# A change to a kernel

A Trainium2 kernel in raw Bass. Each change is traced through the code before it is run; then its result is given, and at the end why.

## The inputs

From the reference program:

~~~python
kernel_name = 'mk_adj_resnorm_d1_adj_r2_649efa'
_drawn_inputs = setup_inputs
def setup_inputs(seed: int=0):
    np.random.seed(seed)
    _w = jnp.asarray
    def _rec_inputs():
        import jax
        import jax.numpy as jnp
        _gk = jax.random.key(seed)
        x = -0.000929 + 1 * jax.random.normal(jax.random.fold_in(_gk, 1), (8192, 128), jnp.float32)
        _w = (1.0 + jnp.arange(8192, dtype=jnp.float32)) ** (-0.5)
        _w = _w / _w.mean()
        _pij = jnp.clip(0.00195312 * _w[:, None] * _w[None, :], 0.0, 1.0)
        _a = jax.random.uniform(jax.random.fold_in(_gk, 2), (8192, 8192)) < _pij
        _af = _a.astype(jnp.float32)
        adj = _af
        return (x, adj)
    x, adj = _rec_inputs()
    def _L0_gnn_setup():
        import jax, jax.numpy as jnp
        import numpy as np
        N, IN_DIM, OUT_DIM, HEADS = (2048, 128, 128, 4)
        D_K = OUT_DIM // HEADS
        NEG_SLOPE = 0.2
        key = jax.random.key(seed)
        k1, k2, k3, k4, k5 = jax.random.split(key, 5)
        H = jax.random.normal(k1, (N, IN_DIM), dtype=jnp.float32)
        A = jax.random.randint(k2, (N, N), 0, 2).astype(jnp.float32)
        W = jax.random.normal(k3, (OUT_DIM, IN_DIM), dtype=jnp.float32) * (1.0 / np.sqrt(IN_DIM))
        a_l = jax.random.normal(k4, (HEADS, D_K), dtype=jnp.float32) * 0.1
        a_r = jax.random.normal(k5, (HEADS, D_K), dtype=jnp.float32) * 0.1
        return {'H': H, 'A': A, 'W': W, 'a_l': a_l, 'a_r': a_r}
    _L0_gnn_all = _L0_gnn_setup()
    _L0_gnn_in = {k: v for k, v in _L0_gnn_all.items() if k in ('W', 'a_l', 'a_r')}
    del _L0_gnn_all
    return {'x': x, 'adj': adj, 'L0_gnn_W': _L0_gnn_in['W'], 'L0_gnn_a_l': _L0_gnn_in['a_l'], 'L0_gnn_a_r': _L0_gnn_in['a_r']}
def setup_inputs(seed=0):
    import zlib
    import numpy as np
    out = dict(_drawn_inputs(seed))
    spreads = {}
    factors = {}
    for name, (base, spread) in spreads.items():
        noise = np.random.default_rng([zlib.crc32(name.encode()), seed]).standard_normal(out[name].shape)
        drawn = base * np.exp(spread * noise) if base else spread * noise
        out[name] = jnp.asarray(drawn.astype(out[name].dtype))
    for name, factor in factors.items():
        out[name] = (out[name] * factor).astype(out[name].dtype)
    return out
~~~

## The kernel

This version passes the check below. Parts that the changes do not touch are left out, as marked.

~~~python
import numpy as np
import concourse.bass as bass
from concourse import mybir
from contextlib import ExitStack
def gat_kernel(nc, x, adj, W, a_l, a_r, out):
    fp32, bf16, fp8, i32 = mybir.dt.float32, mybir.dt.bfloat16, mybir.dt.float8e4, mybir.dt.int32
    ALU, ACT, AX = mybir.AluOpType, mybir.ActivationFunctionType, mybir.AxisListType
    P = 128
    N, D = x.shape
    H, DK = a_l.shape
    SLOPE, EPS = 0.2, 1e-5
    NT = N // P
    SUB = 8
    CI = SUB * P
    NC = N // CI
    NP = 2
    HP = H // NP
    STEPS = NT // 2
    Q = NC * NP * STEPS
    E = DK + 1
    S3 = 3 * E
    ITEMS = 2 * HP * SUB
    PB = 512 // S3
# ... lines 24 to 37 stand in the diff
    BIG = 2.0 ** 100
    BYTES = (0x30, 0x38, 0x38, 0x08)
# ... lines 40 to 56 stand in the diff
    ON_VECTOR = [0]
    for q in range(Q):
        ON_VECTOR.append(ON_VECTOR[q] + (on_scalar(q) < 4))
    COMPARES = [(i, h) for i in range(2) for h in range(HP)]
    ctx = ExitStack()
    with ctx:
        def sb(name, shape, dt):
            return ctx.enter_context(nc.sbuf_tensor(name, shape, dt))
        def sem(name):
            return ctx.enter_context(nc.semaphore(name))
        l_dram = nc.dram_tensor("l_scratch", [NC, H * SUB, P], fp32, kind="Internal").ap()
        v_dram = nc.dram_tensor("v_scratch", [NP, P, NT, VW], bf16, kind="Internal").ap()
        acache = sb("acache", [P, RING, CI], fp8)
        abuf = sb("abuf", [P, 2, SUB, JB * P], fp32)
        lrow = sb("lrow", [P, NP, HP, CI], fp32)
        bmask = sb("bmask", [P, 4, HP, 2, CI], fp8)
        cmask = sb("cmask", [P, 2, HP, 2, CI], fp8)
        vring = sb("vring", [P, 4, 2, VW], bf16)
        rtab = sb("rtab", [P, NT, 2 * H], fp32)
        uu = sb("uu", [P, NC, 2, H, SUB], fp32)
        identf = sb("identf", [P, P], fp32)
        pack = sb("pack", [P, P // 4], bf16)
        diag = sb("diag", [P, P // 4], i32)
        w_nat = sb("w_nat", [P, P], fp32)
        w_t = sb("w_t", [P, WH], fp32)
        acol = sb("acol", [P, 2], fp32)
        ablk = sb("ablk", [P, 2 * H], fp32)
        vt = sb("vt", [P, VS, G, 2 * HP, S3], bf16)
        acc = sb("acc", [P, ITEMS, E], fp32)
        dn = sb("dn", [P, ITEMS], fp32)
        den = sb("den", [P, ITEMS // 2], fp32)
        rden = sb("rden", [P, ITEMS // 2], fp32)
        wgt = sb("wgt", [P, ITEMS], fp32)
        st = sb("st", [P, SUB, 6], fp32)
        mv = sb("mv", [P, SUB, 2], fp32)
        epsc = sb("epsc", [P, 2 * SUB], fp32)
        vrs = sb("vrs", [P, SUB], fp32)
        nmr = sb("nmr", [P, SUB], fp32)
# ... lines 95 to 120 stand in the diff
        um = crow[:, 2 * NT * H:4 * NT * H].rearrange("p (b c h j) -> p b c h j", b=2, h=H, j=SUB)
        lcols = crow[:, 4 * NT * H:5 * NT * H]
        l_t = crow[:, 5 * NT * H:6 * NT * H].rearrange("p (a n) -> p a n", n=P)
        psum = ctx.enter_context(nc.psum_tensor("psum", [P, BANKS, 512], fp32))
# ... lines 125 to 137 stand in the diff
        v_in = [sem(f"v_in{k}") for k in range(4)]
        lrow_in, cmp_act, cmp_dve = [sem("lrow_in0"), sem("lrow_in1")], sem("cmp_act"), sem("cmp_dve")
        b_ready, c_ready, half_done, mm_done, bank_free = (sem(s) for s in ("b_ready", "c_ready", "half_done", "mm_done", "bank_free"))
        dn_step, pm_done, ov_done, mn_done, em_done = (sem(s) for s in ("dn_step", "pm_done", "ov_done", "mn_done", "em_done"))
        xr_in, z_done, o_done, st_done, mv_ready = (sem(s) for s in ("xr_in", "z_done", "o_done", "st_done", "mv_ready"))
        var_done, vrs_done, nmr_done, y_ready, y_stored = (sem(s) for s in ("var_done", "vrs_done", "nmr_done", "y_ready", "y_stored"))
        block = ctx.enter_context(nc.Block())
        def wait(eng, s, value):
            if not (isinstance(value, int) and value <= 0):
                eng.wait_ge(s, value)
        @block.sync
        def _(sp):
            def load_block(n):
                c, jb = n // BLOCKS, n % BLOCKS
                wait(sp, tr_done, JB // 2 * (n - 1))
                for half in range(2):
                    rows = adj[c * CI + half * CI // 2:c * CI + (half + 1) * CI // 2, jb * JB * P:(jb + 1) * JB * P]
                    sp.dma_start(abuf[:, n % 2, half * SUB // 2:(half + 1) * SUB // 2],
                                 rows.rearrange("(j p) m -> p j m", p=P)).then_inc(a_loaded[n % 2], 16)
            def load_lrow(c, p):
# ... lines 158 to 171 stand in the diff
                sp.wait_ge(v_lo, n + 1)
                sp.dma_start(v_dram[p, :, G * g:G * g + G], vt[:, n % VS].rearrange("q t i e -> q t (i e)")).then_inc(v_out[n % VS], 16)
            def as_bytes(rows, c, s):
                return rows[c * CI:(c + 1) * CI, :].rearrange("(j s w) d -> s w j d", s=4, w=P // 4)[s]
            def load_xr(c):
                wait(sp, z_done, c)
                if c == 0:
                    sp.wait_ge(v_lo, NP * NG)
                for s in range(4):
                    sp.dma_start(xr[s::4], as_bytes(x, c, s)).then_inc(xr_in, 16)
            def store_y(c):
                sp.wait_ge(y_ready, SUB * (c + 1))
                for s in range(4):
                    sp.dma_start(as_bytes(out, c, s), yout[s::4]).then_inc(y_stored, 16)
            sp.dma_start(w_nat[:, :], W[:, :]).then_inc(w_in, 16)
# ... lines 187 to 211 stand in the diff
                    loaded += 1
                turned += len(TURNED[q])
                if s == 3 and p == 1 and c < NC - 1:
# ... lines 215 to 226 stand in the diff
        @block.tensor
# ... lines 228 to 262 stand in the diff
                    pe.wait_ge(a_loaded[buf], 32 * (r // 4 + 1))
                wait(pe, evac_done, r)
                for i in range(2):
                    at = (2 * r + i) % JB
                    for j in range(SUB):
                        block_hi = abuf[:, buf, j, at * P:(at + 1) * P].bitcast(bf16)[:, 1::2]
                        last = nc.tensor.matmul(trp[:, i, j * P // 4:(j + 1) * P // 4], block_hi, pack[:, :], start=True, stop=True)
                last.then_inc(tr_done, 1)
            def step(q):
                c, p, s = WHERE[q]
                w = c * NP + p
                def product(mask, item, i, h, b, j):
                    bank, at = item // PB, item % PB
                    opening = s == 0 and i == 0 and at == 0
                    if opening:
# ... lines 278 to 285 stand in the diff
                        for j in range(SUB):
                            last = product(bmask[:, q % 4, h], h * SUB + j, i, h, 0, j)
                last.then_inc(half_done, 1)
                for r in TURNED[q]:
                    turn_pair(r)
                pe.wait_ge(c_ready, q + 1)
                for i in range(2):
                    for h in range(HP):
# ... lines 294 to 319 stand in the diff
                nc.scalar.copy(acache[:, at:at + 2].rearrange("p t n -> p (t n)").bitcast(i32),
                               trp.rearrange("p i n -> p (i n)")).then_inc(evac_done, 1)
            def part(n, e, src, done):
                dst = vt[:, n % VS].rearrange("p t i e -> p (t i) e")
                nc.scalar.copy(dst[:, :, e:e + E], src).then_inc(done, 1)
            def highest(n):
# ... lines 326 to 346 stand in the diff
                    last = nc.scalar.activation(bmask[:, q % 4, h, i], lrow[:, p, h], ACT.Relu,
                                                bias=rtab[:, t, H + hh:H + hh + 1], scale=BIG, saturate=False)
                last.then_inc(cmp_act, 1)
            def elu_exp(w):
                c, p = w // NP, w % NP
                mine = slice(p * HP * DK, (p + 1) * HP * DK)
                act.wait_ge(mn_done, w + 1)
                wait(act, y_stored, 4 * 16 * c)
# ... lines 355 to 358 left out
                    nc.scalar.activation(yout[:, j], zz[:, j], ACT.Identity, bias=nmr[:, j:j + 1],
                                         scale=vrs[:, j:j + 1]).then_inc(y_ready, 1)
            act.wait_ge(um_done, 1)
            for b in range(2):
# ... lines 363 to 368 stand in the diff
                    compare(q + 2)
# ... lines 370 to 380 stand in the diff
            elu_exp(NC * NP - 1)
            normalise(NC - 1, range(SUB))
        @block.vector
        def _(dve):
            dve.wait_ge(consts_zero, 1)
            dve.wait_ge(a_in, 32)
# ... lines 387 to 414 stand in the diff
            r_top = rmax.rearrange("p (o h) -> p o h", o=1).to_broadcast([P, NT, H])
# ... lines 416 to 465 stand in the diff
                at = (c * NT + 2 * s) % RING
                pair = words(acache[:, at:at + 2].rearrange("p t n -> p (t n)"))
                return pair.rearrange("p (o n) -> p o n", o=1).to_broadcast([P, HP, 2 * CI // 4])
            def mask_words(mask):
                return words(mask.rearrange("p h i n -> p h (i n)"))
            def add_diagonal(c, half):
                n = c * NT + SUB * c + 4 * half
                dve.wait_ge(evac_done, n // 2 + 2)
                row = words(acache.rearrange("p t n -> p (t n)"))
                at = (n % RING * CI + 4 * half * P) // 4
                loops = bass.AP(row.tensor, row.offset + at, [row.ap[0], [(CI + P) // 4, 4], [1, P // 4]])
                nc.vector.tensor_tensor(loops, loops, diag.rearrange("p (o n) -> p o n", o=1).to_broadcast([P, 4, P // 4]),
# ... lines 478 to 485 stand in the diff
                for i, h in COMPARES[on_scalar(q):]:
                    t, hh = 2 * s + i, p * HP + h
                    last = nc.vector.tensor_scalar(bmask[:, q % 4, h, i], lrow[:, p, h], rtab[:, t, hh:hh + 1], None,
                                                   ALU.is_ge, saturate=False)
                last.then_inc(cmp_dve, 1)
            def mask_b(q):
                c, p, s = WHERE[q]
                dve.wait_ge(evac_done, STEPS * c + s + 1)
                dve.wait_ge(cmp_act, q + 1)
                wait(dve, cmp_dve, ON_VECTOR[q + 1])
                if s >= 4 * c or p > 0:
                    dve.wait_ge(diag_done, 2 * c + (2 if p > 0 or s >= 4 * c + 2 else 1))
                m = mask_words(bmask[:, q % 4])
                nc.vector.tensor_tensor(m, m, adj_words(c, s), ALU.bitwise_and).then_inc(b_ready, 1)
            def mask_c(q):
# ... lines 501 to 506 stand in the diff
                for b in banks:
                    n = min(PB, ITEMS - b * PB)
                    nc.vector.tensor_reduce(acc[:, b * PB:b * PB + n],
                                            psum[:, b, 0:n * S3].rearrange("p (i s e) -> p i e s", s=3, e=E),
                                            AX.X, ALU.add).then_inc(bank_free, 1)
            def take_first_sums(w):
                dve.wait_ge(half_done, STEPS * (w + 1))
                add_parts(range(FIRST_BANKS))
            def take_last_sums(w):
                dve.wait_ge(mm_done, STEPS * (w + 1))
                add_parts(range(FIRST_BANKS, BANKS))
            def weights(w, part):
# ... lines 519 to 522 left out
                if part == 0:
                    dve.wait_ge(bank_free, BANKS * (w + 1))
                    if w == 0:
                        dve.wait_ge(uu_done, 2)
                    nc.vector.tensor_tensor(halves(dn[:, :]), acc[:, :, DK].rearrange("p (b i) -> p b i", b=2), u_c, ALU.mult).then_inc(dn_step, 1)
                if part == 1:
                    dve.wait_ge(dn_step, 4 * w + 1)
                    nc.vector.tensor_tensor(den[:, :], dn[:, 0:ITEMS // 2], dn[:, ITEMS // 2:ITEMS], ALU.add).then_inc(dn_step, 1)
# ... lines 531 to 553 left out
            def residual(c):
                dve.wait_ge(ov_done, NP * (c + 1))
                dve.wait_ge(xr_in, 4 * 16 * (c + 1))
                wait(dve, y_ready, SUB * c)
                nc.vector.scalar_tensor_tensor(zz[:, :], ov[:, :], 0.0, xr[:, :], ALU.max, ALU.add).then_inc(z_done, 1)
            def add_exp(c):
                dve.wait_ge(em_done, NP * (c + 1))
                dve.wait_ge(z_done, c + 1)
                nc.vector.scalar_tensor_tensor(zz[:, :], em[:, :], -1.0, zz[:, :], ALU.add, ALU.add).then_inc(o_done, 1)
            def statistics(c):
                dve.wait_ge(o_done, c + 1)
                for j in range(SUB):
                    last = nc.vector.bn_stats(st[:, j], zz[:, j])
                last.then_inc(st_done, 1)
            def moments(c):
                dve.wait_ge(st_done, c + 1)
                for j in range(SUB):
                    last = nc.vector.bn_aggr(mv[:, j], st[:, j])
                last.then_inc(mv_ready, 1)
# ... lines 573 to 581 stand in the diff
                mask_b(q)
                if s == 1 and w > 0:
# ... lines 584 to 614 stand in the diff
                        residual(c - 1)
                    if s == 6:
                        add_exp(c - 1)
                    if s == 7:
# ... lines 619 to 623 left out
            w = NC * NP - 1
            take_first_sums(w)
            take_last_sums(w)
            for part in range(4):
                weights(w, part)
# ... lines 629 to 631 left out
            residual(NC - 1)
            add_exp(NC - 1)
            statistics(NC - 1)
            moments(NC - 1)
            mean_part(NC - 1)
        @block.gpsimd
# ... lines 638 to 651 stand in the diff
                pool.wait_ge(var_done, c + 1)
                wait(pool, y_ready, SUB * c)
                nc.gpsimd.tensor_tensor(vrs[:, :], vrs[:, :], epsc[:, SUB:2 * SUB], ALU.pow).then_inc(vrs_done, 1)
_INS = ['x', 'adj', 'L0_gnn_W', 'L0_gnn_a_l', 'L0_gnn_a_r']
_OUTS = [((8192, 128), 'float32')]
def kernel(**inputs):
# ... lines 658 to 663 left out
    for name in _INS:
        a = _np.ascontiguousarray(inputs[name])
        arrays[f"in_{name}_dram"] = a
        args.append(nc.dram_tensor(f"in_{name}_dram", a.shape, _mybir.dt.from_np(a.dtype), kind="ExternalInput").ap())
    for i, (shape, dtype) in enumerate(_OUTS):
        dt = _mybir.dt.from_np(_np.dtype(dtype))
        args.append(nc.dram_tensor(f"out_{i}_dram", shape, dt, kind="ExternalOutput").ap())
# ... lines 671 to 674 left out
~~~

## The check

Each version is built for the chip and then run in the instruction-level simulator with its race detector on. The run must end, and the outputs must be finite and agree with the reference within bounds. A version can fail by a data race, a semaphore race, a deadlock, NaN or inf, wrong values, a read of memory that it has not written, or a refusal by the build. The simulator fills memory that was never written with NaN and refuses most reads of bytes that still belong to an earlier tile. The race detector takes semaphore waits and drains, with what follows from them, as order. Queue order serves between TensorE's matmuls and transposes, except in the row-tile case below; on another engine it does not order a compute instruction's write after an earlier compute instruction's read, whatever the distance. It also counts as data races, when nothing orders them, two engines on one PSUM bank and 32-partition quadrant, reads included; two matmuls from different row tiles of one tiling mode into one bank and quadrant; and two Pool instructions in which different Q7 cores both read or both write the same 16 partitions, the cores being counted from each operand's start partition. A wait on an engine's compute instruction covers its earlier compute instructions. Most reads of SBUF or PSUM bytes last written under another tensor's name are refused, padding included.

## Change 1, to the kernel above

~~~diff
--- before.py
+++ after.py
@@ -24,14 +24,16 @@
     BANKS = -(-ITEMS // PB)
     FIRST_BANKS = HP * SUB // PB
     VW = HP * 2 * S3
-    WH = H * E + 2 * H
+    WH = H * DK + 2 * H
+    WB = NT * HP * E
     JB = 4
     BLOCKS = NT // JB
     XG = NT // 4
     G = 8
     NG = NT // G
     EVERY_STEPS = STEPS // NG
-    AHEAD = 8
+    AHEAD = 4
+    XS = 8
     LEAD = 18
     RING = NT + 4
     VS = 3
@@ -40,17 +42,18 @@
     def step_no(c, p, s):
         return (c * NP + p) * STEPS + s
     def pairs_at(q):
-        if q < 24:
+        if q < STEPS + 2 - AHEAD:
             return [AHEAD + q]
-        if q % 2 or 26 < q < STEPS:
+        if q % 2 or q < STEPS:
             return []
-        r = (NT + q - 24) // 2 if q < STEPS else q // 2 + LEAD
-        return [r] if r < NC * STEPS else []
+        return [q // 2 + LEAD] if q // 2 + LEAD < NC * STEPS else []
     WHERE = [(c, p, s) for c in range(NC) for p in range(NP) for s in range(STEPS)]
     TURNED = [pairs_at(q) for q in range(Q)]
     assert [n for t in TURNED for n in t] == list(range(AHEAD, NC * STEPS))
     def on_scalar(q):
         c, p, s = WHERE[q]
+        if q < STEPS:
+            return 2 if s % 5 == 4 else 3
         if s in ((1, 3, 6, 8), (1, 3))[p]:
             return 4
         return 2 if s >= (9, 7)[p] and (s - (9, 7)[p]) % 4 == 0 else 3
@@ -95,26 +98,23 @@
         vv = sb("vv", [P, NT, H, 2], fp32)
         rmax1 = sb("rmax1", [P, H], fp32)
         rmax = sb("rmax", [P, H], fp32)
-        LATE = max(ITEMS * DK + 5 * SUB * D, (4 * G + NT) * HP * E)
+        VF = G * 2 * HP * E
+        LATE = max(ITEMS * DK + 5 * SUB * D, 2 * VF + WB)
         late = sb("late", [P, LATE], fp32)
         pm = late[:, 0:ITEMS * DK].rearrange("p (i d) -> p i d", d=DK)
         ov, mn, em, zz, xr = (late[:, ITEMS * DK + i * SUB * D:ITEMS * DK + (i + 1) * SUB * D].rearrange("p (j d) -> p j d", d=D)
                               for i in range(5))
         yout = em
-        VF = G * 2 * HP * E
-        WB = NT * HP * E
         whole = acache.rearrange("p t n -> p (t n)").bitcast(fp32)
-        wh = whole[:, (RING * CI) // 4 - NT * WH:].rearrange("p (t w) -> p t w", w=WH)
-        first = whole[:, (RING * CI) // 4 - NT * WH - 4 * VF:]
-        vf = [first[:, i * VF:(i + 1) * VF].rearrange("p (i e) -> p i e", e=E) for i in (0, 1)]
-        vr = [first[:, i * VF:(i + 1) * VF].rearrange("p (i e) -> p i e", e=E) for i in (2, 3)]
-        vf.append(late[:, 0:VF].rearrange("p (i e) -> p i e", e=E))
-        vr.append(late[:, VF:2 * VF].rearrange("p (i e) -> p i e", e=E))
-        wh_b = late[:, 2 * VF:2 * VF + WB].rearrange("p (t w) -> p t w", w=HP * E)
-        assert 2 * AHEAD * CI <= RING * CI - 4 * NT * WH - 16 * VF
+        x_t = whole[:, 4 * CI:4 * CI + N].rearrange("p (t n) -> p t n", n=P)
+        wh = [whole[:, RING * CI // 4 - WB:].rearrange("p (t w) -> p t w", w=HP * E),
+              late[:, 2 * VF:2 * VF + WB].rearrange("p (t w) -> p t w", w=HP * E)]
+        lrow_flat, acc_flat = lrow[:, 1].rearrange("p h n -> p (h n)"), acc.rearrange("p i e -> p (i e)")
+        vf = [lrow_flat[:, 0:VF].rearrange("p (i e) -> p i e", e=E), late[:, 0:VF].rearrange("p (i e) -> p i e", e=E)]
+        vr = [acc_flat.rearrange("p (i e) -> p i e", e=E), late[:, VF:2 * VF].rearrange("p (i e) -> p i e", e=E)]
+        assert VF == ITEMS * E and 4 * CI + N <= RING * CI // 4 - WB
         brow = bmask.rearrange("p s h i n -> p (s h i n)").bitcast(fp32)
-        xs = brow[:, 0:4 * 4 * P].rearrange("p (s j d) -> p s j d", s=4, d=P)
-        x_t = brow[:, 16 * P:24 * P].rearrange("p (s n) -> p s n", s=2)
+        xs = brow.rearrange("p (s j d) -> p s j d", s=XS, d=P)
         crow = cmask.rearrange("p s h i n -> p (s h i n)").bitcast(fp32)
         dr = crow[:, 0:NT * H].rearrange("p (t h) -> p t h", h=H)
         tl = crow[:, NT * H:2 * NT * H].rearrange("p (c h j) -> p c h j", h=H, j=SUB)
@@ -125,13 +125,14 @@
         trp = ctx.enter_context(nc.psum_tensor("trp", [P, 2, CI // 4], fp32))
         consts_zero, consts, w_in, a_in = sem("consts_zero"), sem("consts"), sem("w_in"), sem("a_in")
         w_tr, ablk_done, wa_done, wt_done = (sem(s) for s in ("w_tr", "ablk_done", "wa_done", "wt_done"))
-        x_in = [sem(f"x_in{s}") for s in range(4)]
-        x_tr, x_copied, wh_done, wh_copied = sem("x_tr"), sem("x_copied"), sem("wh_done"), sem("wh_copied")
+        x_in = [sem(f"x_in{s}") for s in range(XS)]
+        x_tr, wh_done, wh_copied = sem("x_tr"), sem("wh_done"), sem("wh_copied")
+        x_copied, lr_done, l_wide, l_wide_in = [sem("x_copied0"), sem("x_copied1")], sem("lr_done"), sem("l_wide"), sem("l_wide_in")
         rmax1_done, rmax_done, tab_step, um_done = sem("rmax1_done"), sem("rmax_done"), sem("tab_step"), sem("um_done")
         vv_done, uu_done, tl_done = sem("vv_done"), sem("uu_done"), sem("tl_done")
         l_tr, l_copied, l_stored, l_back = sem("l_tr"), sem("l_copied"), sem("l_stored"), sem("l_back")
         v_prod, v_hi, v_rest, v_mid, v_lo = (sem(s) for s in ("v_prod", "v_hi", "v_rest", "v_mid", "v_lo"))
-        wh_ones, wh_moved = sem("wh_ones"), sem("wh_moved")
+        wh_ones = sem("wh_ones")
         v_out = [sem(f"v_out{k}") for k in range(VS)]
         a_loaded = [sem("a_loaded0"), sem("a_loaded1")]
         tr_done, evac_done, pack_made, diag_done = sem("tr_done"), sem("evac_done"), sem("pack_made"), sem("diag_done")
@@ -158,14 +159,18 @@
                 if c > 0:
                     sp.wait_ge(cmp_act, step_no(c - 1, p, STEPS - 1) + 1)
                     sp.wait_ge(cmp_dve, ON_VECTOR[step_no(c - 1, p, STEPS - 1) + 1])
+                else:
+                    sp.wait_ge(l_stored, 16)
+                    sp.wait_ge(v_hi, NG)
+                    sp.wait_ge(v_rest, NG)
                 src = l_dram[c:c + 1, p * HP * SUB:(p + 1) * HP * SUB].rearrange("o i n -> o (i n)").to_broadcast([P, HP * CI])
                 sp.dma_start(lrow[:, p].rearrange("q h n -> q (h n)"), src).then_inc(lrow_in[p], 16)
             def load_v(q):
                 c, p, s = WHERE[q]
-                wait(sp, mm_done, q - 3)
-                if c == 0 and s % EVERY_STEPS == 0:
-                    n = p * NG + s // EVERY_STEPS
-                    sp.wait_ge(v_out[n % VS], 16 * (n // VS + 1))
+                sp.wait_ge(mm_done, q - 3)
+                if q == NP * STEPS:
+                    for n in range(NP * NG - VS, NP * NG):
+                        sp.wait_ge(v_out[n % VS], 16 * (n // VS + 1))
                 sp.dma_start(vring[:, q % 4], v_dram[p, :, 2 * s:2 * s + 2]).then_inc(v_in[q % 4], 16)
             def store_v(n):
                 p, g = n // NG, n % NG
@@ -187,25 +192,18 @@
             sp.dma_start(acol[:, 0:1], a_l.rearrange("h (k o) -> (h k) o", o=1)).then_inc(a_in, 16)
             sp.dma_start(acol[:, 1:2], a_r.rearrange("h (k o) -> (h k) o", o=1)).then_inc(a_in, 16)
             for g in range(XG):
-                wait(sp, x_tr, g - 3)
-                sp.dma_start(xs[:, g % 4], x[g * 4 * P:(g + 1) * 4 * P, :].rearrange("(j p) d -> p j d", p=P)).then_inc(x_in[g % 4], 16)
+                wait(sp, x_tr, g - XS + 1)
+                sp.dma_start(xs[:, g % XS], x[g * 4 * P:(g + 1) * 4 * P, :].rearrange("(j p) d -> p j d", p=P)).then_inc(x_in[g % XS], 16)
             load_block(0)
             load_block(1)
             sp.wait_ge(l_copied, 1)
             sp.dma_start(l_dram.rearrange("(a c) i p -> (c i) a p", a=2), l_t[:, :]).then_inc(l_stored, 16)
-            sp.wait_ge(l_stored, 16)
-            load_lrow(0, 0)
-            load_lrow(0, 1)
-            for g in range(NG):
-                if g in (1, 3, 5, 7):
-                    load_block({1: 2, 3: 3, 5: 4, 7: 5}[g])
-                store_v(g)
-            for q in range(3):
-                load_v(q)
-            loaded, turned = 6, AHEAD
+            loaded, turned = 2, AHEAD
             for q in range(Q):
                 c, p, s = WHERE[q]
-                if q + 3 < Q:
+                if c == 0 and s % EVERY_STEPS == 1:
+                    store_v(q // EVERY_STEPS)
+                if NP * STEPS <= q + 3 < Q:
                     load_v(q + 3)
                 while loaded < NC * BLOCKS and JB // 2 * (loaded - 1) <= turned:
                     load_block(loaded)
@@ -215,12 +213,13 @@
                     load_lrow(c + 1, 0)
                 if s == 3 and p == 0 and c > 0:
                     load_lrow(c, 1)
-                if q < STEPS + 1 and s % EVERY_STEPS == 0 and q > 0:
-                    store_v(NG + q // EVERY_STEPS - 1)
-                if s == 16 and p == (0 if c else 1):
-                    if c > 0:
-                        store_y(c - 1)
+                if s == 26 and q < STEPS:
+                    load_lrow(0, 1)
+                if c > 0 and p == 0 and s == 16:
+                    store_y(c - 1)
                     load_xr(c)
+                if s == 30 and q > STEPS and c == 0:
+                    load_xr(0)
             assert loaded == NC * BLOCKS
             store_y(NC - 1)
             sp.wait_ge(y_stored, 4 * 16 * NC)
@@ -228,35 +227,41 @@
         def _(pe):
             pe.wait_ge(consts, 1)
             pe.wait_ge(w_in, 16)
-            nc.tensor.transpose(psum[:, BANKS - 1, 0:P], w_nat[:, :], identf[:, :]).then_inc(w_tr, 1)
+            nc.tensor.transpose(psum[:, 6, 0:P], w_nat[:, :], identf[:, :]).then_inc(w_tr, 1)
             pe.wait_ge(ablk_done, 1)
-            nc.tensor.matmul(psum[:, BANKS - 2, 0:2 * H], w_nat[:, :], ablk[:, :], start=True, stop=True).then_inc(wa_done, 1)
+            nc.tensor.matmul(psum[:, 5, 0:2 * H], w_nat[:, :], ablk[:, :], start=True, stop=True).then_inc(wa_done, 1)
             pe.wait_ge(wt_done, 2)
+            def scores(g):
+                pe.wait_ge(x_copied[g % 2], g // 2 + 1)
+                for tile in range(4 * g, 4 * g + 4):
+                    last = nc.tensor.matmul(psum[:, 6, 2 * H * tile:2 * H * tile + 2 * H], x_t[:, tile], w_t[:, H * DK:WH],
+                                            start=(tile == 0), stop=True, skip_group_check=True)
+                if g == XG - 1:
+                    last.then_inc(lr_done, 1)
+            def wide_rows():
+                for h in range(HP):
+                    column = w_t[:, H * DK + h:H * DK + h + 1].to_broadcast([P, P])
+                    for half in range(2):
+                        rows = x_t[:, 4 * half:4 * half + 4].rearrange("d t (s w) -> d t w s", s=4)
+                        nc.tensor.matmul(psum[:, 2 + 2 * h + half, :], column, rows, start=True, stop=True).then_inc(l_wide, 1)
             def project(g):
-                pe.wait_ge(x_copied, g + 1)
-                wait(pe, wh_copied, 2 * (g - 1))
+                wait(pe, wh_copied, 4 * (g - 1))
                 for j in range(4):
-                    last = nc.tensor.matmul(psum[:, 2 + 2 * (g % 2) + j // 2, (j % 2) * WH:(j % 2 + 1) * WH],
-                                            x_t[:, g % 2, j * P:(j + 1) * P], w_t[:, :], start=(j % 2 == 0), stop=True,
-                                            skip_group_check=True)
+                    last = nc.tensor.matmul(psum[:, 2 + 2 * (g % 2) + j // 2, (j % 2) * H * DK:(j % 2 + 1) * H * DK],
+                                            x_t[:, 4 * g + j], w_t[:, 0:H * DK], start=(j % 2 == 0), stop=True, skip_group_check=True)
                 last.then_inc(wh_done, 1)
             for g in range(XG):
-                pe.wait_ge(x_in[g % 4], 16 * (g // 4 + 1))
-                wait(pe, x_copied, g - 1)
+                pe.wait_ge(x_in[g % XS], 16 * (g // XS + 1))
+                wait(pe, x_copied[g % 2], g // 2)
                 for j in range(4):
-                    last = nc.tensor.transpose(psum[:, g % 2, j * P:(j + 1) * P], xs[:, g % 4, j], identf[:, :])
+                    last = nc.tensor.transpose(psum[:, g % 2, j * P:(j + 1) * P], xs[:, g % XS, j], identf[:, :])
                 last.then_inc(x_tr, 1)
                 if g > 0:
-                    project(g - 1)
-            project(XG - 1)
-            pe.wait_ge(tab_step, 1)
-            for a in range(2):
-                last = nc.tensor.transpose(psum[:, BANKS - 1, a * P:(a + 1) * P], lcols[:, a * P:(a + 1) * P], identf[:, :])
-            last.then_inc(l_tr, 1)
-            pe.wait_ge(l_copied, 1)
-            for a in range(2):
-                last = nc.tensor.transpose(psum[:, BANKS - 2, a * P:(a + 1) * P], l_t[:, a], identf[:, :])
-            last.then_inc(l_back, 1)
+                    scores(g - 1)
+                if g == 3:
+                    wide_rows()
+            scores(XG - 1)
+            pe.wait_ge(l_wide_in, 4)
             def turn_pair(r):
                 buf = r // 2 % 2
                 if r % 2 == 0:
@@ -278,8 +283,16 @@
                         wait(pe, bank_free, BANKS * (w - 1) + bank + 1)
                     col = (h * 2 + b) * S3
                     return nc.tensor.matmul(psum[:, bank, at * S3:(at + 1) * S3], mask[:, i, j * P:(j + 1) * P],
-                                            vring[:, q % 4, i, col:col + S3], start=opening, stop=True, skip_group_check=True)
-                pe.wait_ge(v_in[q % 4], 16 * (q // 4 + 1))
+                                            values(i, col), start=opening, stop=True, skip_group_check=True)
+                def values(i, col):
+                    if c == 0:
+                        n = q // EVERY_STEPS
+                        return vt[:, n % VS, 2 * (q % EVERY_STEPS) + i].rearrange("p k w -> p (k w)")[:, col:col + S3]
+                    return vring[:, q % 4, i, col:col + S3]
+                if c == 0:
+                    pe.wait_ge(v_lo, q // EVERY_STEPS + 1)
+                else:
+                    pe.wait_ge(v_in[q % 4], 16 * ((q - NP * STEPS) // 4 + 1))
                 pe.wait_ge(b_ready, q + 1)
                 for i in range(2):
                     for h in range(HP):
@@ -294,26 +307,61 @@
                         for j in range(SUB):
                             last = product(cmask[:, q % 2, h], (HP + h) * SUB + j, i, h, 1, j)
                 last.then_inc(mm_done, 1)
+            def turn_l():
+                pe.wait_ge(tab_step, 1)
+                for a in range(2):
+                    last = nc.tensor.transpose(psum[:, 0, a * P:(a + 1) * P], lcols[:, a * P:(a + 1) * P], identf[:, :])
+                last.then_inc(l_tr, 1)
+            def turn_l_back():
+                pe.wait_ge(l_copied, 1)
+                for a in range(2):
+                    last = nc.tensor.transpose(psum[:, 1, a * P:(a + 1) * P], l_t[:, a], identf[:, :])
+                last.then_inc(l_back, 1)
             pe.wait_ge(pack_made, 1)
-            for r in range(AHEAD):
+            for g in range(XG):
+                project(g)
+                if g == 1:
+                    turn_l()
+                if g == 4:
+                    turn_l_back()
+                if g in (6, 9):
+                    turn_pair(g // 3 - 2)
+            for r in range(2, AHEAD):
                 turn_pair(r)
-            pe.wait_ge(wh_copied, 2 * XG)
+            pe.wait_ge(wh_copied, 4 * XG)
             pe.wait_ge(tl_done, 1)
             for q in range(Q):
                 step(q)
         @block.scalar
         def _(act):
-            for g in range(XG):
+            for g in range(1, XG, 2):
+                act.wait_ge(x_tr, g + 1)
+                nc.scalar.copy(x_t[:, 4 * g:4 * g + 4].rearrange("p t n -> p (t n)"), psum[:, g % 2, :]).then_inc(x_copied[1], 1)
+                if g in (5, 7):
+                    for half in range(2):
+                        k = g - 5 + half
+                        act.wait_ge(l_wide, k + 1)
+                        nc.scalar.copy(lrow[:, 0, k // 2, half * CI // 2:(half + 1) * CI // 2], psum[:, 2 + k, :]).then_inc(l_wide_in, 1)
+            act.wait_ge(wh_ones, 2)
+            def copy_wh(g):
                 act.wait_ge(wh_done, g + 1)
                 for b in range(2):
-                    nc.scalar.copy(wh[:, 4 * g + 2 * b:4 * g + 2 * b + 2, :],
-                                   psum[:, 2 + 2 * (g % 2) + b, 0:2 * WH].rearrange("p (t w) -> p t w", w=WH)).then_inc(wh_copied, 1)
+                    both = psum[:, 2 + 2 * (g % 2) + b, 0:2 * H * DK].rearrange("p (t h d) -> p t h d", t=2, h=H)
+                    at = 4 * g + 2 * b
+                    for p in range(NP):
+                        nc.scalar.copy(wh[p][:, at:at + 2].rearrange("p t (h e) -> p t h e", e=E)[:, :, :, 0:DK],
+                                       both[:, :, p * HP:(p + 1) * HP]).then_inc(wh_copied, 1)
+            copy_wh(0)
+            copy_wh(1)
             act.wait_ge(tab_step, 3)
             for b, scale in enumerate((1.0, SLOPE)):
                 nc.scalar.activation(vv[:, :, :, b], dr[:, :, :], ACT.Exp, scale=scale).then_inc(vv_done, 1)
             def evacuate(r):
                 act.wait_ge(tr_done, r + 1)
-                if 2 * r >= RING:
+                if 2 * r < RING:
+                    last_group = ((r + 1) * 2 * CI // 4 - 1 - (RING * CI // 4 - WB)) // (G * HP * E)
+                    wait(act, v_prod, last_group + 1)
+                else:
                     before = r - RING // 2
                     act.wait_ge(c_ready, step_no(before // STEPS, 1, before % STEPS) + 1)
                 at = 2 * r % RING
@@ -326,21 +374,30 @@
                 act.wait_ge(v_prod, n + 1)
                 if n >= VS:
                     act.wait_ge(v_out[n % VS], 16 * (n // VS))
-                part(n, 0, vf[n % 2 if n < NG else 2], v_hi)
+                    act.wait_ge(mm_done, EVERY_STEPS * (n - VS + 1))
+                part(n, 0, vf[n // NG], v_hi)
             def middle(n):
                 act.wait_ge(v_rest, n + 1)
-                part(n, E, vr[n % 2 if n < NG else 2], v_mid)
-            for g in range(NG + 1):
-                if g < NG:
-                    highest(g)
-                if g > 0:
-                    middle(g - 1)
-                    if g - 1 < AHEAD:
-                        evacuate(g - 1)
+                part(n, E, vr[n // NG], v_mid)
+            copy_wh(2)
+            highest(0)
+            copy_wh(3)
+            copy_wh(4)
+            middle(0)
+            copy_wh(5)
+            copy_wh(6)
+            evacuate(0)
+            copy_wh(7)
+            copy_wh(8)
+            highest(1)
+            copy_wh(9)
+            evacuate(1)
+            for g in range(10, XG):
+                copy_wh(g)
             def compare(q):
                 c, p, s = WHERE[q]
-                if s == 0:
-                    act.wait_ge(lrow_in[p], 16 * (c + 1))
+                if s == 0 and (p > 0 or c > 0):
+                    act.wait_ge(lrow_in[p], 16 * (c + p))
                 wait(act, mm_done, q - 3)
                 for i, h in COMPARES[:on_scalar(q)]:
                     t, hh = 2 * s + i, p * HP + h
@@ -363,6 +420,8 @@
                 nc.scalar.activation(uu[:, :, b], um[:, b], ACT.Exp).then_inc(uu_done, 1)
             compare(0)
             compare(1)
+            for r in range(2, AHEAD):
+                evacuate(r)
             for q in range(Q):
                 c, p, s = WHERE[q]
                 if q + 2 < Q:
@@ -370,11 +429,11 @@
                 if q > 0:
                     for n in TURNED[q - 1]:
                         evacuate(n)
-                if q < STEPS and s % EVERY_STEPS == 1:
-                    highest(NG + s // EVERY_STEPS)
-                if q < STEPS and s % EVERY_STEPS == 3:
-                    middle(NG + s // EVERY_STEPS)
-                if s == 5 and q > STEPS:
+                if q % EVERY_STEPS == 1 and q // EVERY_STEPS + 1 < NP * NG:
+                    middle(q // EVERY_STEPS + 1)
+                if q % EVERY_STEPS == 3 and q // EVERY_STEPS + 2 < NP * NG:
+                    highest(q // EVERY_STEPS + 2)
+                if q > STEPS and s == (30 if c == 0 else 5):
                     elu_exp(c * NP + p - 1)
                 if c > 0 and p == 0 and s in (12, 13, 14, 15):
                     normalise(c - 1, (2 * s - 24, 2 * s - 23))
@@ -387,28 +446,26 @@
             for h in range(H):
                 last = nc.vector.tensor_copy(ablk[h * DK:(h + 1) * DK, h:h + H + 1:H], acol[h * DK:(h + 1) * DK, :])
             last.then_inc(ablk_done, 1)
-            dve.wait_ge(consts_zero, 3)
+            dve.wait_ge(consts_zero, 2)
             dve.wait_ge(w_tr, 1)
-            nc.vector.tensor_copy(w_t[:, 0:H * E].rearrange("p (h e) -> p h e", e=E)[:, :, 0:DK],
-                                  psum[:, BANKS - 1, 0:P].rearrange("p (h d) -> p h d", d=DK)).then_inc(wt_done, 1)
+            nc.vector.tensor_copy(w_t[:, 0:H * DK], psum[:, 6, 0:P]).then_inc(wt_done, 1)
             dve.wait_ge(wa_done, 1)
-            nc.vector.tensor_copy(w_t[:, H * E:WH], psum[:, BANKS - 2, 0:2 * H]).then_inc(wt_done, 1)
+            nc.vector.tensor_copy(w_t[:, H * DK:WH], psum[:, 5, 0:2 * H]).then_inc(wt_done, 1)
             dve.wait_ge(consts, 1)
             for s, byte in enumerate(BYTES):
                 rows = slice(32 * s, 32 * s + 32)
                 nc.vector.tensor_scalar(pack[rows, :], identf[rows, rows], float(byte << 8 * s), None, ALU.mult)
                 last = nc.vector.tensor_scalar(diag[rows, :], identf[rows, rows], float(byte << 8 * s), None, ALU.mult)
             last.then_inc(pack_made, 1)
-            for g in range(XG):
+            for g in range(0, XG, 2):
                 dve.wait_ge(x_tr, g + 1)
-                wait(dve, wh_done, g - 1)
-                nc.vector.tensor_copy(x_t[:, g % 2], psum[:, g % 2, :]).then_inc(x_copied, 1)
-            dve.wait_ge(wh_copied, 2 * XG)
-            l_all, r_all = wh[:, :, H * E:H * E + H], wh[:, :, H * E + H:WH]
+                nc.vector.tensor_copy(x_t[:, 4 * g:4 * g + 4].rearrange("p t n -> p (t n)"), psum[:, g % 2, :]).then_inc(x_copied[0], 1)
+            dve.wait_ge(lr_done, 1)
+            lr = psum[:, 6, :].rearrange("p (t w) -> p t w", w=2 * H)
+            l_all, r_all = lr[:, :, 0:H], lr[:, :, H:2 * H]
+            nc.vector.tensor_reduce(rmax1[:, :], r_all.rearrange("p t h -> p h t"), AX.X, ALU.max).then_inc(rmax1_done, 1)
             nc.vector.tensor_copy(lcols.rearrange("p (c h j) -> p c h j", h=H, j=SUB),
                                   l_all.rearrange("p (c j) h -> p c h j", j=SUB)).then_inc(tab_step, 1)
-            nc.vector.tensor_reduce(rmax1[:, :], r_all.rearrange("p t h -> p h t"), AX.X, ALU.max).then_inc(rmax1_done, 1)
-            nc.vector.memset(wh[:, :, 0:H * E].rearrange("p t (h e) -> p t h e", e=E)[:, :, :, DK], 1.0).then_inc(wh_ones, 1)
             nc.vector.tensor_scalar(rtab[:, :, 0:H], r_all, -1.0, None, ALU.mult)
             nc.vector.tensor_scalar(rtab[:, :, H:2 * H], r_all, BIG, None, ALU.mult).then_inc(tab_step, 1)
             dve.wait_ge(rmax_done, 1)
@@ -416,50 +473,45 @@
             nc.vector.tensor_tensor(dr[:, :, :], r_all, r_top, ALU.subtract).then_inc(tab_step, 1)
             dve.wait_ge(l_tr, 1)
             nc.vector.tensor_copy(l_t.rearrange("p a (w s) -> p a s w", s=4),
-                                  psum[:, BANKS - 1, 0:2 * P].rearrange("p (a s w) -> p a s w", a=2, s=4)).then_inc(l_copied, 1)
+                                  psum[:, 0, 0:2 * P].rearrange("p (a s w) -> p a s w", a=2, s=4)).then_inc(l_copied, 1)
             nc.vector.memset(epsc[:, 0:SUB], EPS)
             nc.vector.memset(epsc[:, SUB:2 * SUB], -0.5)
             dve.wait_ge(vv_done, 2)
             def weigh(n):
                 p, g = n // NG, n % NG
-                to = vf[n % 2 if n < NG else 2]
-                wait(dve, v_rest, n - (1 if n < NG else 0))
-                wait(dve, v_hi, n - (1 if n < NG else 0))
-                if n == NG:
-                    dve.wait_ge(wh_moved, 1)
-                w4 = (wh_b if p else wh)[:, G * g:G * g + G, 0:HP * E].rearrange("p t (h e) -> p t h e", e=E)
-                v5 = to.rearrange("p (t h b) e -> p t h b e", h=HP, b=2)
+                if g > 0:
+                    dve.wait_ge(v_rest, n)
+                    dve.wait_ge(v_hi, n)
+                if p == 0:
+                    dve.wait_ge(wh_copied, 8 * (g + 1))
+                w4 = wh[p][:, G * g:G * g + G].rearrange("p t (h e) -> p t h e", e=E)
+                v5 = vf[p].rearrange("p (t h b) e -> p t h b e", h=HP, b=2)
                 for b in range(2):
                     vb = vv[:, G * g:G * g + G, p * HP:(p + 1) * HP, b].rearrange("p t (h o) -> p t h o", o=1).to_broadcast([P, G, HP, E])
                     last = nc.vector.tensor_tensor(v5[:, :, :, b], w4, vb, ALU.mult)
                 last.then_inc(v_prod, 1)
             def rest(n):
-                k = n % 2 if n < NG else 2
                 dst = vt[:, n % VS].rearrange("p t i e -> p (t i) e")
                 dve.wait_ge(v_hi, n + 1)
-                wait(dve, v_mid, n - (1 if n < NG else 0))
-                wait(dve, v_lo, n - (1 if n < NG else 0))
-                nc.vector.tensor_tensor(vr[k], vf[k], dst[:, :, 0:E], ALU.subtract).then_inc(v_rest, 1)
+                if n % NG > 0:
+                    dve.wait_ge(v_mid, n)
+                    dve.wait_ge(v_lo, n)
+                nc.vector.tensor_tensor(vr[n // NG], vf[n // NG], dst[:, :, 0:E], ALU.subtract).then_inc(v_rest, 1)
             def lowest(n):
-                k = n % 2 if n < NG else 2
                 dst = vt[:, n % VS].rearrange("p t i e -> p (t i) e")
                 dve.wait_ge(v_mid, n + 1)
-                nc.vector.tensor_tensor(dst[:, :, 2 * E:S3], vr[k], dst[:, :, E:2 * E], ALU.subtract).then_inc(v_lo, 1)
+                nc.vector.tensor_tensor(dst[:, :, 2 * E:S3], vr[n // NG], dst[:, :, E:2 * E], ALU.subtract).then_inc(v_lo, 1)
             weigh(0)
-            for g in range(NG):
-                if g + 1 < NG:
-                    weigh(g + 1)
-                rest(g)
-                if g > 0:
-                    lowest(g - 1)
-            lowest(NG - 1)
+            rest(0)
             dve.wait_ge(l_back, 1)
-            l_rows = psum[:, BANKS - 2, 0:2 * P].rearrange("p (c h j) -> p c h j", h=H, j=SUB)
+            l_rows = psum[:, 1, 0:2 * P].rearrange("p (c h j) -> p c h j", h=H, j=SUB)
             top = rmax.rearrange("p (o h q) -> p o h q", o=1, q=1).to_broadcast([P, NC, H, SUB])
             nc.vector.tensor_tensor(tl, l_rows, top, ALU.add).then_inc(tl_done, 1)
+            weigh(1)
             dve.wait_ge(tl_done, 1)
             nc.vector.tensor_scalar(um[:, 0], tl, 1.0 - SLOPE, 0.0, ALU.mult, ALU.min)
             nc.vector.tensor_scalar(um[:, 1], tl, SLOPE - 1.0, 0.0, ALU.mult, ALU.min).then_inc(um_done, 1)
+            lowest(0)
             def words(ap):
                 return ap.bitcast(i32)
             def adj_words(c, s):
@@ -478,8 +530,10 @@
                                         ALU.bitwise_or).then_inc(diag_done, 1)
             def compare(q):
                 c, p, s = WHERE[q]
-                if s == 0:
-                    dve.wait_ge(lrow_in[p], 16 * (c + 1))
+                if q == 0:
+                    dve.wait_ge(l_wide_in, 4)
+                elif s == 0:
+                    dve.wait_ge(lrow_in[p], 16 * (c + p))
                 if on_scalar(q) == 4:
                     return
                 wait(dve, mm_done, q - 3)
@@ -501,6 +555,8 @@
                 c, p, s = WHERE[q]
                 dve.wait_ge(b_ready, q + 1)
                 wait(dve, mm_done, q - 1)
+                if q == 1:
+                    dve.wait_ge(l_stored, 16)
                 nc.vector.tensor_tensor(mask_words(cmask[:, q % 2]), adj_words(c, s), mask_words(bmask[:, q % 4]),
                                         ALU.bitwise_xor).then_inc(c_ready, 1)
             def add_parts(banks):
@@ -573,9 +629,8 @@
             def mean_part(c):
                 dve.wait_ge(vrs_done, c + 1)
                 nc.vector.scalar_tensor_tensor(nmr[:, :], mv[:, :, 0], -1.0, vrs[:, :], ALU.mult, ALU.mult).then_inc(nmr_done, 1)
+            compare(0)
             add_diagonal(0, 0)
-            add_diagonal(0, 1)
-            compare(0)
             for q in range(Q):
                 c, p, s = WHERE[q]
                 w = c * NP + p
@@ -584,31 +639,31 @@
                     weights(w - 1, 0)
                 if s == 2 and w > 0:
                     weights(w - 1, 2)
-                if s == 3 and w > 0:
+                if w > 0 and s == (28 if w == 1 else 3):
                     weigh_sums(w - 1)
-                if s == 4 and w > 0:
+                if w > 0 and s == (29 if w == 1 else 4):
                     lower(w - 1)
                 if q + 1 < Q:
                     compare(q + 1)
                 if s == 0 and w > 0:
                     take_first_sums(w - 1)
                 mask_c(q)
-                if q <= STEPS and s % EVERY_STEPS == 0:
-                    if q > 0:
-                        lowest(NG + q // EVERY_STEPS - 1)
-                    if q < STEPS:
-                        weigh(NG + q // EVERY_STEPS)
-                if q < STEPS and s % EVERY_STEPS == 2:
-                    rest(NG + s // EVERY_STEPS)
+                if q % EVERY_STEPS == 0 and q // EVERY_STEPS + 1 < NP * NG:
+                    rest(q // EVERY_STEPS + 1)
+                if q % EVERY_STEPS == 2:
+                    if q // EVERY_STEPS + 1 < NP * NG:
+                        lowest(q // EVERY_STEPS + 1)
+                    if q // EVERY_STEPS + 2 < NP * NG:
+                        weigh(q // EVERY_STEPS + 2)
                 if s == 0 and w > 0:
                     take_last_sums(w - 1)
-                if c > 0 and p == 0 and s in (4 * c - 1, 4 * c + 1):
+                if p == 0 and s in (4 * c - 1, 4 * c + 1):
                     add_diagonal(c, (s - 4 * c + 1) // 2)
                 if s == 1 and w > 0:
                     weights(w - 1, 1)
                 if s == 2 and w > 0:
                     weights(w - 1, 3)
-                if s == 3 and w > 0:
+                if w > 0 and s == (28 if w == 1 else 3):
                     add_halves(w - 1)
                 if p == 0 and c > 0:
                     if s == 5:
@@ -638,14 +693,13 @@
         def _(pool):
             nc.gpsimd.memset(ablk[:, :], 0.0).then_inc(consts_zero, 1)
             nc.gpsimd.memset(identf[:, :], 0.0).then_inc(consts_zero, 1)
-            nc.gpsimd.memset(w_t[:, :], 0.0).then_inc(consts_zero, 1)
             pool.wait_ge(consts_zero, 2)
             nc.gpsimd.affine_select(out=identf[:, :], in_=identf[:, :], compare_op=ALU.not_equal, fill=1.0, base=0,
                                     pattern=[[-1, P]], channel_multiplier=1).then_inc(consts, 1)
+            for p in range(NP):
+                nc.gpsimd.memset(wh[p].rearrange("p t (h e) -> p t h e", e=E)[:, :, :, DK], 1.0).then_inc(wh_ones, 1)
             pool.wait_ge(rmax1_done, 1)
             nc.gpsimd.partition_all_reduce(rmax[:, :], rmax1[:, :], P, bass.bass_isa.ReduceOp.max).then_inc(rmax_done, 1)
-            pool.wait_ge(wh_ones, 1)
-            nc.gpsimd.tensor_copy(wh_b[:, :, :], wh[:, :, HP * E:H * E]).then_inc(wh_moved, 1)
             for c in range(NC):
                 pool.wait_ge(mv_ready, c + 1)
                 nc.gpsimd.tensor_tensor(vrs[:, :], mv[:, :, 1], epsc[:, 0:SUB], ALU.add).then_inc(var_done, 1)
~~~

### Trace

1. Hunks, in order. Constants: NT=64, STEPS=32, E=33, BANKS=7, RING=68, XG=16, NG=8, EVERY_STEPS=4.
- WH=136, WB=4224, AHEAD=4, XS=8.
- `pairs_at` and `on_scalar` rescheduled.
- Aliases: `x_t`, `wh[0]` in acache; `vf[0]` in `lrow[:,1]`; `vr[0]` in acc; `vf[1]`, `vr[1]`, `wh[1]` in late; `xs` over all of bmask.
- Semaphores: 8 `x_in`, two `x_copied`, `lr_done`, `l_wide`, `l_wide_in`; `wh_moved` removed.
- SP: new waits in `load_lrow`, `load_v`; loads and stores moved.
- PE: `scores` (bank 6), `wide_rows` (banks 2-5), `project`, `turn_l` (bank 0), `turn_l_back` (bank 1); c=0 reads `vt` directly.
- ACT: odd `x_t` copies, lrow copies, `copy_wh`, `evacuate` and `highest` waits, new order.
- DVE: reads bank 6; `weigh`/`rest`/`lowest`, diagonal and epilogue moved.
- Pool: ones memsets; `w_t` memset and `wh_b` copy removed.

2. Asserts. `pairs_at` gives 4..33 for q<30, 34 at q=32, then up to 255: contiguous. VF=1056=32·33. `whole` has 17408 words; `x_t` is 4096..12288, `wh[0]` 13184..17408. LATE=2112+4224=6336, the old (32+64)·66. `xs`: 8·4·128=4096 words, exactly bmask.

3. x phase. Load g=8 waits `x_tr` 1 before reusing slot 0; PE waits `x_in[0]` 32. Transpose g waits `x_copied[g%2]` g//2, so g=2 follows copy 0 and g=15 follows copy 13. Each `x_copied` has one incrementing engine. `w_t` is wholly written (128+8 columns), which covers the removed memset.

4. PSUM banks. Banks 5 and 6 are rewritten after `pe.wait_ge(wt_done, 2)`. `scores` fills 64·8=512 columns, with `start` on tile 0 only. The Trainium skill (PSUM — Partial Sum Buffer) states that such a start clears the bank's bits, so later disjoint columns overwrite. `wide_rows` at g=3 reads tiles 0..7, covered by `scores(0)` and `scores(1)`. ACT reads bank 2+k after `l_wide` k+1, and nothing else targets that bank until `project`, which follows `l_wide_in` 4. `project(2)` waits `wh_copied` 4, all copies of group 0. Bank 0 is free through `scores(14)` (`x_copied[0]` 8), bank 1 through `scores(15)`. Step 0 follows `wh_copied` 64 and `tl_done`, the latter after every DVE read of banks 0, 1, 6.

5. Layout of the new lrow. The `l_t` copy puts row s·32+w at position w·4+s. `"d t (s w) -> d t w s"` streams row s·32+w at position w·4+s. k=0,1 fill head 0, k=2,3 head 1: they agree. Both matmul operands are fp32 SBUF; N=512 fits one bank. On a zero-step stationary operand (`column`) the Trainium skill does not say; this stays an open risk of refusal.

6. Who orders lrow[:,0]? DVE `compare(0)` waits `l_wide_in` 4. ACT `compare(0)` reads its own writes; `um_done` ← `tl_done` ← `l_back` ← PE's `l_wide_in` wait gives the order. `lrow_in[0]` now starts at c=1, so 16·c; `lrow_in[1]` is 16·(c+1). Both equal `16 * (c + p)`.

7. Does `evacuate` overwrite live data in acache? Pair r covers words 512r..512r+511. Pairs 8..23 cover `x_t`; `tr_done` 9 comes from a matmul after all `project` calls, and matmuls complete in program order. Pair 25: (13311−13184)//528=0, waits `v_prod` 1. Pair 33: 4223//528=7, waits `v_prod` 8, given at DVE q=22, needed at ACT q=30. Pairs below 25 give a non-positive count and touch no `wh[0]` word.

8. Value chain. `weigh(g)` waits `wh_copied` 8(g+1): g=0 needs groups 0,1, and g=7 needs 64, which also covers `wh[1]`. The ones columns arrive through ACT's `wh_ones` 2. For group n: weigh at q=4n−6, highest 4n−5, rest 4n−4, middle 4n−3, lowest 4n−2, PE use at 4n under `v_lo` n+1. `weigh(n)` waits `v_rest`, `v_hi` n; `rest(n)` waits `v_mid`, `v_lo` n; n=0 and n=8 write fresh buffers. `highest(3)` waits `v_out[0]` 16 and `mm_done` 4, the steps 0..3 that read slot 0. `values` picks tile 2(q%4)+i of group q//4, i.e. tile 2s+i.

9. Alias hand-overs. `load_lrow(0,1)` waits `v_hi` 8 and `v_rest` 8, the last readers of `vf[0]`. acc is first written after `half_done` 32, which follows PE's `v_lo` 8 at q=28. In late, `lowest(15)` runs at q=58; `mask_c(59)` waits `b_ready` 60, a later DVE instruction, so pm, ov, mn at q=60,61 are ordered. `elu_exp(0)` writes em after `mn_done` 1; `load_xr(0)` waits `v_lo` 16. The bodies of `weigh_sums`, `lower`, `add_halves` are left out. Every alias is written and read under one tensor name.

10. cmask. Slot 0 (words 0..1023) holds dr, tl, um: closed by `vv_done` 2 and `cmp_act` 1, which follows the `uu` activations. Slot 1 holds lcols and `l_t`: `l_tr`, `l_back`, and the added `l_stored` wait at q=1 close it.

11. `load_v`. The first is q=64, issued at SP q=61 after `store_v(15)`. It waits slots 1,2,0 at 80,80,96: groups 13,14,15 are the 5th, 5th and 6th stores of their slots. PE waits `v_in[0]` 16 at q=64, rising 16 per four steps.

12. Deadlock in the prologue? `highest(0)` needs `weigh(0)`, which needs `l_tr` (after `project(1)`), `vv_done` and copies 0,1, all earlier. `turn_pair(1)` needs `evacuate(0)`, which needs `copy_wh(6)` and `turn_pair(0)` at g=6. `highest(1)` needs `weigh(1)`: `l_back` (g=4) and `wh_copied` 16. Pair 3 needs `evacuate(2)`, after `um_done`. No cycle forms.

13. Deadlock through SP? At `store_v(n)` (q=4n+1) blocks up to 3+2n are issued, enough for pair 4n+7; `lowest(n)` needs about pair 4n. `load_lrow(0,1)` at q=26 needs DVE q=24 and pair 29; its first user is ACT q=30. `add_diagonal(0,1)` at s=1 waits `evac_done` 4 and precedes `mask_b(2)`, the first to need `diag_done` 2.

14. Weighing. No unordered access, stale read, miscount or cycle appears in the printed lines. The riskiest new access is PE's direct read of `vt` against `highest`'s overwrite, closed by `act.wait_ge(mm_done, EVERY_STEPS * (n - VS + 1))`. Residual risk lies in the zero-step `column` operand and the omitted epilogue bodies. The version is expected to pass.

Verdict before the run: it passes the check (chance of passing: 77 in 100).

### Result

The version passed the check. It also gave the right result on a Trainium2 chip.

## Why change 1 passed

A near version failed with a data race:

~~~text
RaceCondition: Single-core race (core 0)
WRITE(cmask) without proper synchronization with prior op READ(cmask) that updates l_stored to 16, but this WRITE only waited on l_stored >= 0. The prior op is SDMA packets on HWDGE queue of SP (qSPDynamicHW) engines 0,1,2,3,4,5,6,7,8,9,10,11,12,13,14,15 (#23 on engine 0).
Prior Instruction I-84 :  SP DMACopy wait:S[l_copied]>=1 out=[dt.float32@l_scratch_set:[[128, 128], [16384, 2], [1, 128]]] in=[dt.float32@cmask_set+1280:[[2048, 128], [128, 2], [1, 128]]] queue=qSPDynamicHW mode=Copy oob_is_err=True cce_op=AluOpType.bypass single_packet=False ant_dge_precooked=True  update:S[l_stored]+=16
[cut]
~~~

From that version to this one:

~~~diff
--- before.py
+++ after.py
@@ -202,4 +202,6 @@
             for q in range(Q):
                 c, p, s = WHERE[q]
+                if c == 0 and s % EVERY_STEPS == 1:
+                    store_v(q // EVERY_STEPS)
                 if NP * STEPS <= q + 3 < Q:
                     load_v(q + 3)
@@ -214,6 +216,4 @@
                 if s == 26 and q < STEPS:
                     load_lrow(0, 1)
-                if c == 0 and s % EVERY_STEPS == 1:
-                    store_v(q // EVERY_STEPS)
                 if c > 0 and p == 0 and s == 16:
                     store_y(c - 1)
@@ -556,4 +556,6 @@
                 dve.wait_ge(b_ready, q + 1)
                 wait(dve, mm_done, q - 1)
+                if q == 1:
+                    dve.wait_ge(l_stored, 16)
                 nc.vector.tensor_tensor(mask_words(cmask[:, q % 2]), adj_words(c, s), mask_words(bmask[:, q % 4]),
                                         ALU.bitwise_xor).then_inc(c_ready, 1)
~~~

The riskiest spot is the scratch that shares bytes with `cmask`. A `cmask` slot is 2·2·1024 fp8 bytes, 1024 fp32 words. `l_t` is `crow[:, 5 * NT * H:6 * NT * H]`, words 1280..1535, inside slot 1; the message's source `cmask_set+1280` is that slice. SP's DMA to `l_dram` reads it, and `mask_c(1)` writes `cmask[:, q % 2]` over it.

In the earlier kernel, `sp.wait_ge(l_stored, 16)` stood before `load_lrow(0, 0)`, and DVE's `compare(0)` waited on `lrow_in`, so every mask write followed the store. The change fills `lrow[:, 0]` from PSUM and defers the `l_stored` wait to `load_lrow(0, 1)` at `s == 26`, which cuts that chain. The added `if q == 1: dve.wait_ge(l_stored, 16)` restores it.

Without that line the near version raced: a write of `cmask` that "only waited on l_stored >= 0" against I-84. The writer is cut from the message; in the printed code the first later write of those bytes is the `bitwise_xor` of `mask_c(1)`. The other difference, `store_v` moved ahead of the loads in SP's loop, adds no wait on `l_stored`.

The rule: a compute instruction may overwrite a buffer that a DMA reads only once that DMA is known complete, as by a wait, directly or through a chain, on its full increment. It comes from the message; the Trainium skill (DMA: Bandwidth & Descriptors) states that only the whole 16 signals a finished transfer.

The trace in hindsight. Step 10 decided it: it placed `l_t` in slot 1 of `cmask` and named the `l_stored` wait at q=1, the line whose absence raced. One count in step 13 is false from n=8 on: `turned` gains nothing at q=30 and 31 and then one pair every second step, so blocks up to 3+2n are issued at `store_v(n)` only for n up to 7 (n=8 has block 18, not 19); the run still ended. Step 14 named the `vt` overwrite as the riskiest access; the near run points to the `cmask` alias instead. The pass and the chip run settle the zero-step `column` operand of step 5. Step 9 rested partly on the left-out bodies of `weigh_sums`, `lower`, `add_halves` and on `elu_exp`'s unprinted write; step 13's "needs about pair 4n" was an estimate, settled only by the run ending.

To carry over. When a change removes or defers a wait on a DMA's completion semaphore, list the aliased buffers that DMA reads and check that the first later writer of those bytes still waits, directly or through a chain, for the full 16.
